# A change to a kernel

A Trainium2 kernel in Tile for eight cores. Each change is traced through the code before it is run; then its result is given, and at the end why.

## The inputs

From the reference program:

~~~python
kernel_name = 'mk_sandwich_d1_jaxref_r8_e8132b'
~~~

The reference program's inputs, by name, type and shape, before any split over the cores:

~~~text
L0_attn_hidden_states: bfloat16 [2, 512, 512]
L0_attn_in_proj_w: bfloat16 [18560, 512]
L0_attn_conv_w: bfloat16 [10240, 1, 4]
L0_attn_conv_b: bfloat16 [10240]
L0_attn_dt_bias: bfloat16 [128]
L0_attn_A_log: bfloat16 [128]
L0_attn_D: bfloat16 [128]
L0_attn_norm_w: bfloat16 [8192]
L0_attn_out_proj_w: bfloat16 [512, 8192]
L0_ffn_base_W: bfloat16 [512, 512]
L0_ffn_gate_W: bfloat16 [28, 512]
L0_ffn_lora_A: bfloat16 [28, 8, 512]
L0_ffn_lora_B: bfloat16 [28, 512, 8]
~~~

## The kernel

This version passes the check below.

~~~python
import concourse.bass as bass
import concourse.tile as tile
from concourse import mybir
ALL = ("core_a", "core_b", "hbm")
BF = mybir.dt.bfloat16
F32 = mybir.dt.float32
U32 = mybir.dt.uint32
AF = mybir.ActivationFunctionType
OP = mybir.AluOpType
GROUPS = [list(range(8))]
def input_shard_spec():
    return {
        "L0_attn_dt_bias": (ALL,),
        "L0_attn_A_log": (ALL,),
        "L0_attn_D": (ALL,),
        "L0_attn_norm_w": (ALL,),
        "L0_attn_out_proj_w": (None, ALL),
    }
def kernel(tc: tile.TileContext, ins: dict, outs: list) -> None:
    nc = tc.nc
    out = outs[0]
    x_in = ins["L0_attn_hidden_states"]
    W = ins["L0_attn_in_proj_w"]
    conv_w = ins["L0_attn_conv_w"]
    conv_b = ins["L0_attn_conv_b"]
    V, S, G, T, Y = nc.vector, nc.scalar, nc.gpsimd, nc.tensor, nc.sync
    EPS = 1e-5
    PE_CONV = {(0, 6), (0, 7), (0, 8), (0, 9), (1, 7), (1, 8), (1, 9)}
    ET = mybir.EngineType
    RS512 = 512.0 ** -0.5
    with (
        tc.sbuf_pool(name="const", bufs=1) as cp,
        tc.sbuf_pool(name="work", bufs=2) as wp,
        tc.sbuf_pool(name="w1", bufs=1) as w1,
        tc.sbuf_pool(name="w3", bufs=3) as w3,
        tc.sbuf_pool(name="w4", bufs=4) as w4,
        tc.psum_pool(name="psA", bufs=8) as psA,
        tc.manual_schedule(engines={ET.PE, ET.Activation, ET.DVE, ET.Pool}),
    ):
        pid = Y.partition_id()
        xt = [cp.tile([128, 4, 512], BF, name=f"xt{b}") for b in range(2)]
        def load_x(b, t0, n):
            S.dma_start(
                out=xt[b][:, t0 : t0 + n, :],
                in_=x_in[b, 128 * t0 : 128 * (t0 + n), :].rearrange("(t p) f -> p t f", p=128),
            )
        alog_bf = cp.tile([128, 16], BF, name="alog_bf")
        dtb_bf = cp.tile([128, 16], BF, name="dtb_bf")
        load_x(0, 0, 2)
        load_x(0, 2, 2)
        S.dma_start(out=alog_bf[:], in_=ins["L0_attn_A_log"][:].partition_broadcast(128))
        load_x(1, 0, 2)
        load_x(1, 2, 2)
        S.dma_start(out=dtb_bf[:], in_=ins["L0_attn_dt_bias"][:].partition_broadcast(128))
        WTdt = cp.tile([128, 4, 16], BF, name="WTdt")
        WTbc = cp.tile([128, 4, 256], BF, name="WTbc")
        WTx = cp.tile([128, 4, 1024], BF, name="WTx")
        WTg = cp.tile([128, 4, 1024], BF, name="WTg")
        def load_wg(q):
            Y.dma_start_transpose(
                out=WTg[:, :, 256 * q : 256 * q + 256],
                in_=W[bass.ds(pid * 1024 + 256 * q, 256), :],
            )
        load_wg(0)
        load_wg(1)
        load_wg(2)
        load_wg(3)
        Y.dma_start_transpose(out=WTbc[:, :, 0:128], in_=W[bass.ds(pid * 128 + 16384, 128), :])
        Y.dma_start_transpose(out=WTbc[:, :, 128:256], in_=W[bass.ds(pid * 128 + 17408, 128), :])
        Y.dma_start_transpose(out=WTdt[:], in_=W[bass.ds(pid * 16 + 18432, 16), :])
        cw_bf = cp.tile([128, 10, 4], BF, name="cw_bf")
        cb_bf = cp.tile([128, 10], BF, name="cb_bf")
        Y.dma_start(out=cw_bf[:, 8, :], in_=conv_w[bass.ds(pid * 128 + 8192, 128), 0, :])
        Y.dma_start(out=cw_bf[:, 9, :], in_=conv_w[bass.ds(pid * 128 + 9216, 128), 0, :])
        Y.dma_start(
            out=cw_bf[:, 0:8, :],
            in_=conv_w[bass.ds(pid * 1024, 1024), 0, :].rearrange("(c p) k -> p c k", p=128),
        )
        with nc.allow_non_contiguous_dma(reason="small per-channel vectors"):
            Y.dma_start(out=cb_bf[:, 8:9], in_=conv_b[bass.ds(pid * 128 + 8192, 128)].unsqueeze(1))
            Y.dma_start(out=cb_bf[:, 9:10], in_=conv_b[bass.ds(pid * 128 + 9216, 128)].unsqueeze(1))
            Y.dma_start(
                out=cb_bf[:, 0:8],
                in_=conv_b[bass.ds(pid * 1024, 1024)].rearrange("(c p) -> p c", p=128),
            )
        for q in range(4):
            Y.dma_start_transpose(
                out=WTx[:, :, 256 * q : 256 * q + 256],
                in_=W[bass.ds(pid * 1024 + (8192 + 256 * q), 256), :],
            )
        ones = cp.tile([128, 128], BF, name="ones")
        ident = cp.tile([128, 128], BF, name="ident")
        Um = cp.tile([128, 128], BF, name="Um")
        SL = cp.tile([128, 128], BF, name="SL")
        V.memset(ones[:], 1.0)
        mhalf = cp.tile([128, 4], F32, name="mhalf")
        V.memset(mhalf[:], -0.5)
        one_c = cp.tile([128, 1], F32, name="one_c")
        V.memset(one_c[:], 1.0)
        G.affine_select(out=ident[:], in_=ones[:], pattern=[[1, 128]], base=0, channel_multiplier=-1,
                        compare_op=OP.is_equal, fill=0.0)
        def rpow(dst, ms_ap, eps):
            p, n = dst.shape[0], dst.shape[1]
            tmp = wp.tile([128, 4], F32, name="rs_tmp", tag="rs_tmp")
            G.tensor_scalar(out=tmp[:p, 0:n], in0=ms_ap, scalar1=eps, scalar2=None, op0=OP.add)
            G.tensor_tensor(out=dst, in0=tmp[:p, 0:n], in1=mhalf[:p, 0:n], op=OP.pow)
        xT = [cp.tile([128, 4, 512], BF, name=f"xT{b}") for b in range(2)]
        ln_mv, ln_rs = {}, {}
        def ln_stats(b, ts):
            mv = cp.tile([128, len(ts), 2], F32, name=f"ln_mv{b}{ts[0]}")
            rs = cp.tile([128, len(ts)], F32, name=f"ln_rs{b}{ts[0]}")
            for u, t in enumerate(ts):
                st = wp.tile([128, 6], F32, name="ln_st", tag="ln_st")
                V.bn_stats(out=st[:], in_=xt[b][:, t, :])
                V.bn_aggr(out=mv[:, u, :], in_=st[:])
                ln_mv[b, t], ln_rs[b, t] = mv[:, u, :], rs[:, u : u + 1]
            rpow(rs[:], mv[:, :, 1], EPS)
        xh_t = {}
        def ln_norm(b, t):
            xh = wp.tile([128, 512], BF, name="xh", tag="xh")
            V.tensor_scalar(out=xh[:], in0=xt[b][:, t, :], scalar1=ln_mv[b, t][:, 0:1], scalar2=ln_rs[b, t],
                            op0=OP.subtract, op1=OP.mult)
            xh_t[b, t] = xh
        def ln_T(b, t, dve_evac=False):
            xh = xh_t[b, t]
            ps = psA.tile([128, 4, 128], BF, name="ps_xT", tag="A")
            for k in range(4):
                T.transpose(ps[:, k, :], xh[:, 128 * k : 128 * k + 128], ident[:])
            if dve_evac:
                V.tensor_copy(out=xT[b][:, :, 128 * t : 128 * t + 128], in_=ps[:])
            else:
                S.activation(xT[b][:, :, 128 * t : 128 * t + 128], ps[:], AF.Copy)
        cw = cp.tile([128, 10, 4], F32, name="cw")
        cb = cp.tile([128, 10], F32, name="cb")
        dtb = cp.tile([128, 16], F32, name="dtb")
        negA = cp.tile([128, 16], F32, name="negA")
        D_f = cp.tile([128, 8], F32, name="D_f")
        nw = cp.tile([128, 8], F32, name="nw")
        D_bf = cp.tile([128, 8], BF, name="D_bf")
        nw_bf = cp.tile([128, 8], BF, name="nw_bf")
        diag = {}
        for ct in range(6, 10):
            diag[ct] = cp.tile([128, 4, 128], BF, name=f"diag{ct}")
        def make_diag(ct):
            G.affine_select(out=diag[ct][:], in_=cw[:, ct, :].unsqueeze(2).to_broadcast([128, 4, 128]),
                            pattern=[[0, 4], [1, 128]], base=0, channel_multiplier=-1, compare_op=OP.is_equal, fill=0.0)
        z = w1.tile([128, 8, 16], F32, name="dt_z")
        nz = w1.tile([128, 8, 16], F32, name="dt_nz")
        dtl = w1.tile([128, 8, 16], F32, name="dt_l")
        dt = cp.tile([128, 8, 16], F32, name="dt")
        dtA = cp.tile([128, 8, 16], BF, name="dtA")
        ea = cp.tile([128, 3, 8, 16], F32, name="ea")
        wd = cp.tile([128, 8, 16], F32, name="wd")
        nUm = cp.tile([128, 128], BF, name="nUm")
        lsp = cp.tile([128, 2, 128], BF, name="lsp")
        sp = cp.tile([128, 3, 2, 128], BF, name="sp")
        rsd = w1.tile([128, 2, 128], F32, name="rsd")
        eaT = cp.tile([128, 128], BF, name="eaT")
        d_q = tc.dram_tile([16, 3, 8, 128], BF, name="d_q")
        d_c = tc.dram_tile([3, 128, 128], BF, name="d_c")
        d_e = tc.dram_tile([8, 2048], BF, name="d_e")
        FLOOR, BIG = -16.0, -29952.0
        dtAc = cp.tile([128, 128], BF, name="dtAc")
        Ll = cp.tile([128, 2, 8, 128], BF, name="Ll")
        Lr = cp.tile([128, 8, 4, 128], BF, name="Lr")
        hsel = cp.tile([128, 2], BF, name="hsel")
        rsel = cp.tile([128, 1], F32, name="rsel")
        def l_sel():
            idr = ident[:].rearrange("p (g r) -> p g r", r=32)
            with nc.allow_low_precision("sums of one 1 and zeros"):
                V.tensor_reduce(out=hsel[:], in_=idr[:, :, 4:10].rearrange("p g (c a) -> p c g a", c=2), op=OP.add,
                                axis=mybir.AxisListType.XY)
                V.tensor_reduce(out=rsel[:], in_=idr[:, :, 0:3], op=OP.add, axis=mybir.AxisListType.XY)
        def l_init():
            for g in range(4):
                r = slice(32 * g, 32 * g + 32)
                G.affine_select(out=Ll[r, 0, 0, :], in_=ones[r, :], pattern=[[1, 128]], base=54,
                                channel_multiplier=-6, compare_op=OP.is_ge, fill=0.0)
                G.affine_select(out=Ll[r, 0, 0, :], in_=Ll[r, 0, 0, :], pattern=[[-1, 128]], base=-49,
                                channel_multiplier=6, compare_op=OP.is_ge, fill=0.0)
                G.affine_select(out=Lr[r, 0, 0:2, :], in_=hsel[r, :].unsqueeze(2).to_broadcast([32, 2, 128]),
                                pattern=[[0, 2], [1, 128]], base=54, channel_multiplier=-6, compare_op=OP.is_ge,
                                fill=BIG)
        def l_rep1():
            V.tensor_scalar(out=Ll[:, 1, 0, :], in0=Ll[:, 0, 0, :], scalar1=rsel[:], scalar2=None, op0=OP.add)
            V.tensor_copy(out=Ll[:, 0, :, :], in_=Ll[:, 1, 0:1, :].to_broadcast([128, 8, 128]))
            V.tensor_copy(out=Ll[:, 1, 1:8, :], in_=Ll[:, 0, 1:8, :])
        def l_rep2():
            V.tensor_copy(out=Lr[:, 0, 2:4, :], in_=Lr[:, 0, 0:2, :])
            V.tensor_copy(out=Lr[:, 1:8, :, :], in_=Lr[:, 0:1, :, :].to_broadcast([128, 7, 4, 128]))
        def l_splits():
            V.tensor_copy(out=sp[:, 0, :, :], in_=psq_t[0][:, 0:2, :])
            V.tensor_tensor(out=rsd[:], in0=psq_t[0][:, 0:2, :], in1=sp[:, 0, :, :], op=OP.subtract)
            G.tensor_copy(out=sp[:, 1, :, :], in_=rsd[:])
            G.tensor_tensor(out=sp[:, 2, :, :], in0=rsd[:], in1=sp[:, 1, :, :], op=OP.subtract)
        def l_out():
            Y.dma_start(out=d_e.rearrange("t (h i) -> (t h) i", i=128), in_=eaT[:])
            Y.dma_start(out=d_c.rearrange("k p i -> p k i"), in_=sp[:, :, 0, :])
            for k in range(3):
                Y.dma_start(out=d_q[:, k, :, :].rearrange("h t j -> t h j"), in_=sp[:, k, 1, :])
        def l_in():
            for g in range(4):
                Y.dma_start(
                    out=Lr[32 * g : 32 * g + 3, 1:8, :, :].rearrange("k t h i -> k t (h i)"),
                    in_=d_c.rearrange("k (t g h) i -> g k t (h i)", g=4, h=4)[g, :, 1:8, :],
                )
                for u in range(2):
                    Y.dma_start(out=Ll[32 * g + 4 : 32 * g + 10, u, :, :].rearrange("r t j -> r (t j)"),
                                in_=d_q[4 * g + 2 * u : 4 * g + 2 * u + 2, :, :, :].rearrange("h k t j -> (h k) (t j)"))
        psq_t = {}
        def dt_mm():
            ps = psA.tile([128, 8, 16], F32, name="ps_dt", tag="A")
            for b in range(2):
                for t in range(4):
                    for k in range(4):
                        T.matmul(ps[:, 4 * b + t, :], lhsT=xT[b][:, k, 128 * t : 128 * t + 128], rhs=WTdt[:, k, :],
                                 start=(k == 0), stop=(k == 3))
            V.tensor_tensor(out=z[:], in0=ps[:], in1=dtb[:].unsqueeze(1).to_broadcast([128, 8, 16]), op=OP.add)
            V.scalar_tensor_tensor(out=nz[:], in0=z[:], scalar=-1.0, in1=z[:], op0=OP.mult, op1=OP.min)
        def dt_softplus():
            S.activation(nz[:], nz[:], AF.Exp)
            S.activation(dtl[:], nz[:], AF.Ln, bias=one_c[:])
        def dt_decay():
            V.scalar_tensor_tensor(out=dt[:], in0=z[:], scalar=0.0, in1=dtl[:], op0=OP.max, op1=OP.add)
            V.tensor_tensor(out=dtA[:], in0=dt[:], in1=negA[:].unsqueeze(1).to_broadcast([128, 8, 16]), op=OP.mult)
            V.tensor_scalar(out=nz[:], in0=dt[:], scalar1=1e-30, scalar2=None, op0=OP.max)
            S.activation(dtl[:], nz[:], AF.Ln)
            dl = dtl[:].rearrange("p a b -> p (a b)")
            G.tensor_copy(out=lsp[:, 0, :], in_=dl)
            G.tensor_tensor(out=lsp[:, 1, :], in0=dl, in1=lsp[:, 0, :], op=OP.subtract)
            V.tensor_scalar(out=dtAc[:], in0=dtA[:].rearrange("p a b -> p (a b)"), scalar1=FLOOR, scalar2=None,
                            op0=OP.max)
        def dt_cs():
            ps2 = psA.tile([128, 3, 128], F32, name="ps_cs", tag="A")
            for i, m in enumerate((Um, ones, SL)):
                T.matmul(ps2[:, i, :], lhsT=m[:], rhs=dtA[:].rearrange("p a b -> p (a b)"), start=True, stop=True)
            S.activation(ea[:].rearrange("p a b c -> p a (b c)"), ps2[:], AF.Exp)
            V.tensor_tensor(out=wd[:], in0=ea[:, 2, :, :], in1=dt[:], op=OP.mult)
            psq = psA.tile([128, 3, 128], F32, name="ps_q", tag="A")
            T.matmul(psq[:, 2, :], lhsT=dtA[:].rearrange("p a b -> p (a b)"), rhs=Um[:], start=True, stop=True)
            T.matmul(psq[:, 0, :], lhsT=dtAc[:], rhs=Um[:], start=True, stop=True)
            T.matmul(psq[:, 1, :], lhsT=dtAc[:], rhs=nUm[:], start=True, stop=False)
            T.matmul(psq[:, 1, :], lhsT=lsp[:, 0, :], rhs=ident[:], start=False, stop=False)
            T.matmul(psq[:, 1, :], lhsT=lsp[:, 1, :], rhs=ident[:], start=False, stop=True)
            S.activation(eaT[:], psq[:, 2, :], AF.Exp)
            psq_t[0] = psq
        xcm = [cp.tile([128, 10, 512], BF, name=f"xcm{b}") for b in range(2)]
        xtok = [cp.tile([128, 4, 1024], BF, name=f"xtok{b}") for b in range(2)]
        btok = [cp.tile([128, 4, 128], BF, name=f"btok{b}") for b in range(2)]
        NX = 4
        xraw = [cp.tile([128, 4 + 512], BF, name=f"xraw{i}") for i in range(NX)]
        for i in range(NX):
            V.memset(xraw[i][:, 0:4], 0.0)
        cnt = [0]
        pend = []
        def flush(n=0):
            while len(pend) > n:
                pend.pop(0)()
        def x_done(b, ct):
            if ct < 8:
                Y.dma_start_transpose(out=xtok[b][:, :, 128 * ct : 128 * ct + 128], in_=xcm[b][:, ct, :])
            elif ct == 8:
                Y.dma_start_transpose(out=btok[b][:], in_=xcm[b][:, 8, :])
        def proj_ct(b, ct, dve_first=False, dve_evac=False):
            ps = psA.tile([128, 512], F32, name="ps_x", tag="A")
            for k in range(4):
                w = WTx[:, k, 128 * ct : 128 * ct + 128] if ct < 8 else WTbc[:, k, 128 * (ct - 8) : 128 * (ct - 7)]
                T.matmul(ps[:], lhsT=w, rhs=xT[b][:, k, :], start=(k == 0), stop=(k == 3))
            if (b, ct) in PE_CONV:
                xr = xraw[cnt[0] % NX]
                cnt[0] += 1
                if dve_evac:
                    V.tensor_copy(out=xr[:, 4:], in_=ps[:])
                else:
                    S.activation(xr[:, 4:], ps[:], AF.Copy)
                def second():
                    ps2 = psA.tile([128, 512], F32, name="ps_c", tag="A")
                    for k in range(4):
                        T.matmul(ps2[:], lhsT=diag[ct][:, k, :], rhs=xr[:, 1 + k : 513 + k], start=(k == 0),
                                 stop=(k == 3))
                    S.activation(xcm[b][:, ct, :], ps2[:], AF.Silu, bias=cb[:, ct : ct + 1])
                    x_done(b, ct)
            else:
                acc = w4.tile([128, 512], F32, name="cacc", tag="cacc")
                if dve_first:
                    V.tensor_scalar(out=acc[:], in0=ps[:], scalar1=cw[:, ct, 3:4], scalar2=cb[:, ct : ct + 1],
                                    op0=OP.mult, op1=OP.add)
                else:
                    S.activation(acc[:], ps[:], AF.Identity, bias=cb[:, ct : ct + 1], scale=cw[:, ct, 3:4])
                for k in (2, 1, 0):
                    s = 3 - k
                    V.scalar_tensor_tensor(out=acc[:, s:], in0=ps[:, : 512 - s], scalar=cw[:, ct, k : k + 1],
                                           in1=acc[:, s:], op0=OP.mult, op1=OP.add)
                def second():
                    S.activation(xcm[b][:, ct, :], acc[:], AF.Silu)
                    x_done(b, ct)
            pend.append(second)
        gt = [cp.tile([128, 4, 1024], BF, name=f"gt{b}") for b in range(2)]
        def proj_gate(b, t, h):
            ps = psA.tile([128, 512], F32, name="ps_g", tag="A")
            for k in range(4):
                T.matmul(ps[:], lhsT=xT[b][:, k, 128 * t : 128 * t + 128], rhs=WTg[:, k, 512 * h : 512 * h + 512],
                         start=(k == 0), stop=(k == 3))
            S.activation(gt[b][:, t, 512 * h : 512 * h + 512], ps[:], AF.Silu)
        diagD = cp.tile([128, 8, 128], BF, name="diagD")
        WoT = cp.tile([128, 8, 512], BF, name="WoT")
        part = xT
        Rt, xdt, GTmt, Mt, yst, vt, vTt, rrt, zt, dect, state, Lt = ({} for _ in range(12))
        bt = lambda i: (i // 4, i % 4)
        def make_R(i):
            b, t = bt(i)
            Rt[i] = wp.tile([128, 16, 128], BF, name="R", tag="M")
            G.affine_select(out=Rt[i][:], in_=dtA[:, i, :].unsqueeze(2).to_broadcast([128, 16, 128]),
                            pattern=[[0, 16], [1, 128]], base=0, channel_multiplier=-1, compare_op=OP.is_ge, fill=0.0)
        def xv(i):
            b, t = bt(i)
            return xtok[b][:, t, :].rearrange("p (h d) -> p h d", d=64)
        def make_xd(i, eng):
            xdt[i] = w3.tile([128, 16, 64], BF, name="xd", tag="xd")
            eng.tensor_tensor(out=xdt[i][:], in0=xv(i), in1=wd[:, i, :].unsqueeze(2).to_broadcast([128, 16, 64]),
                              op=OP.mult)
        def make_xs(i, eng):
            eng.tensor_tensor(out=xv(i), in0=xv(i), in1=dt[:, i, :].unsqueeze(2).to_broadcast([128, 16, 64]),
                              op=OP.mult)
        def make_dec(i):
            b, t = bt(i)
            if t in (1, 2):
                dect[i] = w1.tile([128, 1024], BF, name="dec", tag="dec")
                for h in range(2):
                    hs = slice(512 * h, 512 * h + 512)
                    G.tensor_tensor(out=dect[i][:, hs].rearrange("p (h d) -> p h d", d=64),
                                    in0=state[i - 1][:, hs].rearrange("p (h d) -> p h d", d=64),
                                    in1=ea[:, 1, i, 8 * h : 8 * h + 8].unsqueeze(2).to_broadcast([128, 8, 64]),
                                    op=OP.mult)
        def do_GT(i):
            b, t = bt(i)
            tok = slice(128 * t, 128 * t + 128)
            ps = psA.tile([128, 128], F32, name="ps_G", tag="A")
            T.matmul(ps[:], lhsT=xcm[b][:, 8, tok], rhs=xcm[b][:, 9, tok], start=True, stop=True)
            GTmt[i] = wp.tile([128, 128], BF, name="GTm", tag="GTm")
            V.tensor_tensor(out=GTmt[i][:], in0=ps[:], in1=Um[:], op=OP.mult)
            Mt[i] = wp.tile([128, 16, 128], BF, name="M", tag="M")
        def do_L0(i, q):
            ps = psA.tile([128, 4, 128], F32, name="ps_L", tag="A")
            T.matmul(ps[:], lhsT=SL[:], rhs=Rt[i][:, 4 * q : 4 * q + 4, :], start=True, stop=True)
            Lt[i, q] = ps
        def do_L(i):
            for g in range(4):
                Lt[i, g] = psA.tile([128, 4, 128], F32, name="ps_L", tag="A")
            for u in range(2):
                for g in range(4):
                    r = slice(32 * g, 32 * g + 32)
                    T.matmul(Lt[i, g][:, 2 * u : 2 * u + 2, :], lhsT=Ll[r, u, i, :], rhs=Lr[r, i, 2 * u : 2 * u + 2, :],
                             start=True, stop=True, tile_position=(32 * g, 0))
        Ls = {}
        def do_E(i, q):
            if i < 2:
                if q == 0:
                    both = wp.tile([128, 16, 128], BF, name="L0", tag="CE")
                    Ls[i, 0], Ls[i, 1] = both[:, 0:8, :], both[:, 8:16, :]
            elif q % 2 == 0:
                Ls[i, q // 2] = wp.tile([128, 8, 128], BF, name="L", tag="L")[:]
            d = 4 * (q % 2)
            S.activation(Ls[i, q // 2][:, d : d + 4, :], Lt[i, q][:], AF.Exp)
        def do_M(i, j):
            src = Ls[i, j]
            V.tensor_tensor(out=Mt[i][:, 8 * j : 8 * j + 8, :], in0=src,
                            in1=GTmt[i][:].unsqueeze(1).to_broadcast([128, 8, 128]), op=OP.mult)
        eaB, CEt = {}, {}
        def load_eaB(i):
            k = len(eaB) % 2
            eaB[i] = WTg[:, :, 512 * k : 512 * k + 512]
            Y.dma_start(out=eaB[i], in_=d_e[i, :].rearrange("(q c) -> q c", q=4).partition_broadcast(128))
        def do_CE(i, lo, hi, eng):
            b, t = bt(i)
            if t == 0:
                return
            if i not in CEt:
                CEt[i] = wp.tile([128, 16, 128], BF, name="CE", tag="CE")
            tok = slice(128 * t, 128 * t + 128)
            eng.tensor_tensor(
                out=CEt[i][:, 4 * lo : 4 * hi, :].rearrange("p (q h) i -> p q h i", h=4),
                in0=eaB[i][:, lo:hi, :].rearrange("p q (h i) -> p q h i", h=4),
                in1=xcm[b][:, 9, tok].unsqueeze(1).unsqueeze(1).to_broadcast([128, hi - lo, 4, 128]), op=OP.mult)
        pss_t = {}
        def do_s(i, h):
            b, t = bt(i)
            if t == 3:
                return
            ps = psA.tile([128, 512], F32, name="ps_s", tag="A")
            T.matmul(ps[:], lhsT=btok[b][:, t, :], rhs=xdt[i][:, 8 * h : 8 * h + 8, :], start=True, stop=True)
            pss_t[i, h] = ps
        def do_Sn(i, h):
            b, t = bt(i)
            if t == 3:
                return
            if h == 0:
                state[i] = wp.tile([128, 1024], BF, name="Sn", tag="Sn")
            hs = slice(512 * h, 512 * h + 512)
            if t > 0:
                V.tensor_tensor(out=state[i][:, hs], in0=pss_t[i, h][:], in1=dect[i][:, hs], op=OP.add)
            else:
                V.tensor_copy(out=state[i][:, hs], in_=pss_t[i, h][:])
        psy_t = {}
        def do_y(i, h):
            b, t = bt(i)
            tok = slice(128 * t, 128 * t + 128)
            ps = psA.tile([128, 512], F32, name="ps_y", tag="A")
            for c in range(4):
                ct = 4 * h + c
                T.matmul(ps[:, 128 * c : 128 * c + 128], lhsT=xcm[b][:, ct, tok], rhs=diagD[:, ct, :],
                         start=(c == 0), stop=False, skip_group_check=True)
            for hh in range(8):
                hd = 8 * h + hh
                T.matmul(ps[:, 64 * hh : 64 * hh + 64], lhsT=Mt[i][:, hd, :], rhs=xv(i)[:, hd, :],
                         start=False, stop=(hh == 7 and t == 0), skip_group_check=True)
            for hh in range(8 if t else 0):
                hd = 8 * h + hh
                T.matmul(ps[:, 64 * hh : 64 * hh + 64], lhsT=CEt[i][:, hd, :],
                         rhs=state[i - 1][:, 64 * hd : 64 * hd + 64], start=False, stop=(hh == 7),
                         skip_group_check=True)
            psy_t[i, h] = ps
        def do_v(i, h):
            b, t = bt(i)
            if h == 0:
                vt[i] = wp.tile([128, 1024], BF, name="v", tag="v")
            V.tensor_tensor(out=vt[i][:, 512 * h : 512 * h + 512], in0=psy_t[i, h][:],
                            in1=gt[b][:, t, 512 * h : 512 * h + 512], op=OP.mult)
        pst_t = {}
        def do_T(i):
            if i < 4:
                vTt[i] = wp.tile([128, 8, 128], BF, name="vT", tag="vT")
                Y.dma_start_transpose(out=vTt[i][:], in_=vt[i][:])
                return
            ps = psA.tile([128, 8, 128], BF, name="ps_t", tag="A")
            for c in range(8):
                T.transpose(ps[:, c, :], vt[i][:, 128 * c : 128 * c + 128], ident[:])
            pst_t[i] = ps
            vTt[i] = wp.tile([128, 8, 128], BF, name="vT", tag="vT")
        def do_evac(i):
            if i < 4:
                return
            S.activation(vTt[i][:], pst_t[i][:], AF.Copy)
        def do_T_half(i, h):
            if h == 0:
                vTt[i] = wp.tile([128, 8, 128], BF, name="vT", tag="vT")
            ps = psA.tile([128, 4, 128], BF, name="ps_t", tag="A")
            for c in range(4):
                T.transpose(ps[:, c, :], vt[i][:, 512 * h + 128 * c : 512 * h + 128 * c + 128], ident[:])
            if h == 0:
                S.activation(vTt[i][:, 0:4, :], ps[:], AF.Copy)
            else:
                V.tensor_copy(out=vTt[i][:, 4:8, :], in_=ps[:])
        ss_t = {}
        def do_sq(i):
            ss_t[i] = wp.tile([128, 1], F32, name="ss", tag="ss")
            sq = w1.tile([128, 1024], BF, name="sq", tag="sq")
            S.activation(sq[:], vt[i][:], AF.Square, scale=1.0 / 32.0, accum_out=ss_t[i][:])
        def do_rr(i):
            rrt[i] = wp.tile([128, 1], F32, name="rr", tag="rr")
            rpow(rrt[i][:], ss_t[i][:], EPS)
        def do_out(i, half):
            if half == 0:
                zt[i] = psA.tile([128, 512], F32, name="ps_z", tag="A")
            for c in range(4 * half, 4 * half + 4):
                T.matmul(zt[i][:], lhsT=vTt[i][:, c, :], rhs=WoT[:, c, :], start=(c == 0), stop=(c == 7))
        def do_part(i):
            b, t = bt(i)
            S.activation(part[b][:, t, :], zt[i][:], AF.Copy, scale=rrt[i][:])
        baseT = cp.tile([128, 4, 512], BF, name="baseT")
        GAT = cp.tile([128, 4, 256], BF, name="GAT")
        gw = cp.tile([28, 512], BF, name="gw")
        lb = cp.tile([128, 4, 224], BF, name="lb")
        lbT = cp.tile([112, 2, 512], BF, name="lbT")
        GR = ((0, 0, 4), (1, 0, 4))
        xown = [cp.tile([16 * m, 512], BF, name=f"xown{g}") for g, (_, _, m) in enumerate(GR)]
        xoc = [cp.tile([16 * m, 512], BF, name=f"xoc{g}") for g, (_, _, m) in enumerate(GR)]
        iota_u = cp.tile([128, 28], mybir.dt.int32, name="iota_u")
        iota_f = cp.tile([128, 28], F32, name="iota_f")
        def ffn_loads():
            Y.dma_start_transpose(out=GAT[:, :, 0:224], in_=ins["L0_ffn_lora_A"][:, :, :].rearrange("e r d -> (e r) d"))
            Y.dma_start(out=gw[:], in_=ins["L0_ffn_gate_W"][:, :])
            lbv = ins["L0_ffn_lora_B"][:, :, :].rearrange("e (c p) r -> p c e r", p=128)
            for c in range(4):
                Y.dma_start(out=lb[:, c, :].rearrange("p (e r) -> p e r", r=8), in_=lbv[:, c, :, :])
            for g, (b, t0, m) in enumerate(GR):
                for u in range(m):
                    Y.dma_start(out=xown[g][16 * u : 16 * u + 16, :],
                                in_=x_in[b, bass.ds(pid * 16 + 128 * (t0 + u), 16), :])
        wsum = cp.tile([128, 16], F32, name="wsum")
        bsum = cp.tile([128, 4], F32, name="bsum")
        def scale_wo(ct):
            V.tensor_scalar(out=WoT[:, ct, :], in0=WoT[:, ct, :], scalar1=nw[:, ct : ct + 1], scalar2=None,
                            op0=OP.mult, op1=OP.add, accum_out=wsum[:, ct : ct + 1])
        def center_wo(cts):
            if 0 in cts:
                V.tensor_scalar(out=wsum[:, 8:16], in0=wsum[:, 0:8], scalar1=1.0 / 512.0, scalar2=None, op0=OP.mult)
            for ct in cts:
                V.tensor_scalar(out=WoT[:, ct, :], in0=WoT[:, ct, :], scalar1=wsum[:, 8 + ct : 9 + ct],
                                scalar2=None, op0=OP.subtract)
        lbs = {}
        def ffn_prep_g():
            ps = psA.tile([128, 4, 32], BF, name="ps_gw", tag="A")
            for k in range(4):
                T.transpose(ps[:, k, 0:28], gw[:, 128 * k : 128 * k + 128], ident[:28, :28])
            S.activation(GAT[:, :, 224:252], ps[:, :, 0:28], AF.Copy)
        def ffn_prep_t():
            for j in range(2):
                ps = psA.tile([128, 4, 128], BF, name="ps_lb", tag="A")
                for c in range(4):
                    T.transpose(ps[:112, c, :], lb[:, c, 112 * j : 112 * j + 112], ident[:])
                sm = wp.tile([112, 1], F32, name="lbs", tag="lbs")
                S.activation(lbT[:, j, :], ps[:112].rearrange("p c o -> p (c o)"), AF.Copy, accum_out=sm[:])
                lbs[j] = sm
        def ffn_prep_c():
            for j in range(2):
                sm = lbs[j]
                V.tensor_scalar(out=sm[:], in0=sm[:], scalar1=1.0 / 512.0, scalar2=None, op0=OP.mult)
                V.tensor_scalar(out=lbT[:, j, :], in0=lbT[:, j, :], scalar1=sm[:], scalar2=None, op0=OP.subtract)
        btree = {}
        def ffn_prep_b():
            n, src = 256, baseT
            tree = wp.tile([128, 4, 256], F32, name="tree", tag="M")
            while n >= 16:
                G.tensor_tensor(out=tree[:, :, 0:n], in0=src[:, :, 0:n], in1=src[:, :, n : 2 * n], op=OP.add)
                n, src = n // 2, tree
            btree[0] = tree
        def ffn_prep_b2():
            V.tensor_reduce(out=bsum[:], in_=btree[0][:, :, 0:16], op=OP.add, axis=mybir.AxisListType.X)
            V.tensor_scalar(out=bsum[:], in0=bsum[:], scalar1=1.0 / 512.0, scalar2=None, op0=OP.mult)
            G.tensor_tensor(out=baseT[:], in0=baseT[:], in1=bsum[:].unsqueeze(2).to_broadcast([128, 4, 512]),
                            op=OP.subtract)
        def xown_prep(g):
            n = 16 * GR[g][2]
            st = wp.tile([64, 6], F32, name="xo_st", tag="xo_st")
            mv = wp.tile([64, 2], F32, name="xo_mv", tag="xo_mv")
            V.bn_stats(out=st[:n], in_=xown[g][:])
            V.bn_aggr(out=mv[:n], in_=st[:n])
            V.tensor_scalar(out=xoc[g][:], in0=xown[g][:], scalar1=mv[:n, 0:1], scalar2=None, op0=OP.subtract)
        sel = cp.tile([128, 112], BF, name="sel")
        rx = [WTx[:, i // 2, 512 * (i % 2) : 512 * (i % 2) + 512] for i in range(8)]
        red = {}
        rx0 = WTx[:].rearrange("p k c -> p (k c)")[:, 0:2048].rearrange("p (t f) -> p t f", t=4)
        opened = {}
        def open_send0():
            S.activation(rx0[:, 0, 0:1], vTt[3][:, 0, 0:1], AF.Copy)
            cm = tc.collective(replica_groups=GROUPS, shared_outs=[rx0], sems=1)
            opened[0] = (cm, cm.__enter__())
        def send0():
            cm, cc = opened.pop(0)
            (recv,) = cc.sems
            inc = cc.remote_dma_broadcast_einops(rx0, part[0][:], remote_sem=recv,
                                                 rearrange="R (S q) t f -> S (R q) t f")
            cc.wait_inc(recv, inc, acquire=[rx0])
            cm.__exit__(None, None, None)
        def open_send(i):
            cm = tc.collective(replica_groups=GROUPS, shared_outs=[rx[i]], sems=1)
            opened[i] = (cm, cm.__enter__())
        def send(i):
            b, t = bt(i)
            cm, cc = opened.pop(i)
            (recv,) = cc.sems
            inc = cc.remote_dma_broadcast_einops(rx[i], part[b][:, t, :], remote_sem=recv,
                                                 rearrange="R (S q) f -> S (R q) f")
            cc.wait_inc(recv, inc, acquire=[rx[i]])
            cm.__exit__(None, None, None)
        def do_red(i):
            b, t = bt(i)
            g = b
            _, t0, m = GR[g]
            u = t - t0
            if u == 0:
                red[g] = psA.tile([16 * m, 512], F32, name="ps_red", tag="A")
            T.matmul(red[g][:], lhsT=sel[:, 48 - 16 * u : 48 - 16 * u + 16 * m], rhs=rx[i], start=(u == 0),
                     stop=(u == m - 1))
        fin = [cp.tile([16 * m, 512], BF, name=f"fin{g}") for g, (_, _, m) in enumerate(GR)]
        every = xt
        def gather(g):
            b, t0, m = GR[g]
            dst = every[b][:, t0 : t0 + m, :]
            with tc.collective(replica_groups=GROUPS, shared_outs=[dst], sems=1) as cc:
                (recv,) = cc.sems
                inc = cc.remote_dma_broadcast_einops(dst, fin[g][:], remote_sem=recv,
                                                     repeat="R (t q) f -> S (R q) t f", sizes={"q": 16})
                cc.wait_inc(recv, inc, acquire=[dst])
            Y.dma_start(out=out[b, 128 * t0 : 128 * (t0 + m), :].rearrange("(t p) f -> p t f", p=128), in_=dst)
        class Tail:
            def __init__(self, g):
                self.g, self.n = g, 16 * GR[g][2]
                self.w = {k: cp.tile([self.n, 1], F32, name=f"{k}_{g}") for k in
                          ("ms1", "rs1", "ms2", "rs2", "e3", "ms3", "s3", "df", "ex", "p0")}
            def tl(self, name, shape, dt):
                return cp.tile(shape, dt, name=f"{name}_{self.g}")
            def sqacc(self, src, dst):
                j = w1.tile([128, 1024], BF, name="sq", tag="sq")
                S.activation(j[: self.n, 0:512], src, AF.Square, scale=RS512, accum_out=dst)
            def s1(self):
                w = self.w
                self.sqacc(red[self.g][:], w["ms1"][:])
                rpow(w["rs1"][:], w["ms1"][:], EPS)
            def s2a(self):
                w, n = self.w, self.n
                self.x1c = w1.tile([64, 512], BF, name="x1c", tag="x1c")
                V.scalar_tensor_tensor(out=self.x1c[:n], in0=red[self.g][:], scalar=w["rs1"][:], in1=xoc[self.g][:],
                                       op0=OP.mult, op1=OP.add)
                self.sqacc(self.x1c[:n], w["ms2"][:])
            def s2(self):
                w, n = self.w, self.n
                ps = psA.tile([128, 4, n], BF, name="ps_x2", tag="A")
                for k in range(4):
                    T.transpose(ps[:, k, :], self.x1c[:n, 128 * k : 128 * k + 128], ident[:n, :n])
                self.x2T = self.tl("x2T", [128, 4, n], BF)
                V.tensor_copy(out=self.x2T[:], in_=ps[:])
                rpow(w["rs2"][:], w["ms2"][:], EPS)
                G.tensor_scalar(out=w["e3"][:], in0=w["ms2"][:], scalar1=EPS, scalar2=EPS, op0=OP.add, op1=OP.mult)
            def s3(self):
                n = self.n
                self.psg = psA.tile([n, 32], F32, name="ps_lg", tag="A")
                self.psr = psA.tile([n, 256], F32, name="ps_r", tag="A")
                for ps, lo, hi in ((self.psg, 224, 252), (self.psr, 0, 224)):
                    for k in range(4):
                        T.matmul(ps[:, 0 : hi - lo], lhsT=self.x2T[:, k, :], rhs=GAT[:, k, lo:hi], start=(k == 0),
                                 stop=(k == 3))
            def s3b(self):
                self.psb = psA.tile([self.n, 512], F32, name="ps_b", tag="A")
                for k in range(4):
                    T.matmul(self.psb[:], lhsT=self.x2T[:, k, :], rhs=baseT[:, k, :], start=(k == 0), stop=False)
            def s4a(self):
                w, n = self.w, self.n
                self.m8, self.i8 = self.tl("m8", [n, 8], F32), self.tl("i8", [n, 8], U32)
                self.if8, self.q0, self.q1 = (self.tl("if8", [n, 8], F32), self.tl("q0", [n, 28], F32),
                                              self.tl("q1", [n, 28], F32))
                lg = self.psg[:, 0:28]
                V.max(out=self.m8[:], in_=lg)
                V.tensor_tensor(out=w["df"][:], in0=self.m8[:, 1:2], in1=self.m8[:, 0:1], op=OP.subtract)
                S.activation(w["ex"][:], w["df"][:], AF.Exp, scale=w["rs2"][:])
                V.max_index(out=self.i8[:], in_max=self.m8[:], in_values=lg)
                V.tensor_copy(out=self.if8[:], in_=self.i8[:])
                for q, j in ((self.q0, 0), (self.q1, 1)):
                    V.tensor_scalar(out=q[:], in0=iota_f[:n], scalar1=self.if8[:, j : j + 1], scalar2=None,
                                    op0=OP.is_equal)
            def s4b(self):
                w, n = self.w, self.n
                V.tensor_scalar(out=w["p0"][:], in0=w["ex"][:], scalar1=0.5, scalar2=0.5, op0=OP.mult, op1=OP.add)
                V.scalar_tensor_tensor(out=self.q0[:], in0=self.q1[:], scalar=w["ex"][:], in1=self.q0[:],
                                       op0=OP.mult, op1=OP.add)
                V.reciprocal(out=w["p0"][:], in_=w["p0"][:])
                self.hg = self.tl("hg", [n, 224], BF)
                V.scalar_tensor_tensor(out=self.hg[:].rearrange("p (e r) -> p e r", r=8),
                                       in0=self.psr[:, 0:224].rearrange("p (e r) -> p e r", r=8), scalar=w["p0"][:],
                                       in1=self.q0[:].unsqueeze(2).to_broadcast([n, 28, 8]), op0=OP.mult, op1=OP.mult)
            def s5(self):
                n = self.n
                psh = psA.tile([112, 2, n], BF, name="ps_h", tag="A")
                for j in range(2):
                    T.transpose(psh[:, j, :], self.hg[:, 112 * j : 112 * j + 112], ident[:n, :n])
                self.hT = self.tl("hT", [112, 2, n], BF)
                V.tensor_copy(out=self.hT[:], in_=psh[:])
            def s6(self):
                for j in range(2):
                    T.matmul(self.psb[:], lhsT=self.hT[:, j, :], rhs=lbT[:, j, :], start=False, stop=(j == 1))
                self.x1f = w1.tile([64, 512], F32, name="x1f", tag="x1f")
                V.scalar_tensor_tensor(out=self.x1f[: self.n], in0=red[self.g][:], scalar=self.w["rs1"][:],
                                       in1=xown[self.g][:], op0=OP.mult, op1=OP.add)
                self.sqacc(self.psb[:], self.w["ms3"][:])
                rpow(self.w["s3"][:], self.w["ms3"][:], self.w["e3"][:])
            def s7(self):
                V.scalar_tensor_tensor(out=fin[self.g][:], in0=self.psb[:], scalar=self.w["s3"][:],
                                       in1=self.x1f[: self.n], op0=OP.mult, op1=OP.add)
        eA = cp.tile([128, 16], F32, name="eA")
        warm = cp.tile([128, 512], BF, name="warm")
        V.memset(warm[:], 0.0)
        def keep_warm(n):
            ps = psA.tile([128, 512], F32, name="ps_w", tag="A")
            for _ in range(n):
                T.matmul(ps[:], lhsT=warm[:, 0:128], rhs=warm[:], start=True, stop=True)
        keep_warm(11)
        S.activation(eA[:], alog_bf[:], AF.Exp)
        ln_stats(0, (0,))
        ln_stats(0, (1,))
        ln_norm(0, 0)
        ln_T(0, 0)
        ln_stats(0, (2, 3))
        ln_norm(0, 1)
        ln_T(0, 1)
        proj_gate(0, 0, 0)
        ln_norm(0, 2)
        ln_norm(0, 3)
        ln_T(0, 2)
        ln_T(0, 3)
        G.affine_select(out=Um[:], in_=ones[:], pattern=[[1, 128]], base=0, channel_multiplier=-1,
                        compare_op=OP.is_ge, fill=0.0)
        G.affine_select(out=SL[:], in_=ones[:], pattern=[[-1, 128]], base=0, channel_multiplier=1,
                        compare_op=OP.is_gt, fill=0.0)
        V.tensor_scalar(out=nUm[:], in0=Um[:], scalar1=-1.0, scalar2=None, op0=OP.mult)
        G.iota(iota_u[:], pattern=[[1, 28]], base=0, channel_multiplier=0)
        proj_gate(0, 0, 1)
        ln_stats(1, (0, 1))
        ln_stats(1, (2, 3))
        l_sel()
        l_init()
        proj_gate(0, 1, 0)
        ln_norm(1, 0)
        ln_norm(1, 1)
        ln_T(1, 0)
        ln_T(1, 1)
        proj_gate(0, 1, 1)
        for t in (2, 3):
            ln_norm(1, t)
            ln_T(1, t)
        V.tensor_copy(out=iota_f[:], in_=iota_u[:])
        V.memset(sel[:], 0.0)
        with nc.allow_low_precision("sums of one 1 and seven 0"):
            V.tensor_reduce(out=sel[:, 48:64], in_=ident[:].rearrange("p (r q) -> p q r", q=16), op=OP.add,
                            axis=mybir.AxisListType.X)
        V.tensor_copy(out=dtb[:], in_=dtb_bf[:])
        V.tensor_scalar(out=negA[:], in0=eA[:], scalar1=-1.0, scalar2=None, op0=OP.mult)
        V.tensor_copy(out=cw[:], in_=cw_bf[:])
        V.tensor_copy(out=cb[:], in_=cb_bf[:])
        make_diag(8)
        make_diag(9)
        with nc.allow_non_contiguous_dma(reason="small per-channel vectors"):
            dv = ins["L0_attn_D"][:].rearrange("(c two) -> two c", two=2)
            G.dma_start(out=D_bf[0:64, :], in_=dv[0, :].partition_broadcast(64))
            G.dma_start(out=D_bf[64:128, :], in_=dv[1, :].partition_broadcast(64))
            G.dma_start(out=nw_bf[:], in_=ins["L0_attn_norm_w"][:].rearrange("(c p) -> p c", p=128))
        dt_mm()
        dt_softplus()
        proj_ct(0, 8, dve_evac=True)
        proj_ct(0, 9, dve_evac=True)
        dt_decay()
        make_R(0)
        make_R(1)
        proj_ct(0, 0, dve_first=True)
        dt_cs()
        l_rep1()
        l_rep2()
        l_splits()
        l_out()
        l_in()
        proj_ct(0, 1, dve_first=True)
        proj_ct(0, 2, dve_first=True)
        for q in range(4):
            do_L0(0, q)
            do_E(0, q)
        for q in range(4):
            do_L0(1, q)
            do_E(1, q)
        flush(2)
        G.tensor_copy(out=nw[:], in_=nw_bf[:])
        G.tensor_copy(out=D_f[:], in_=D_bf[:])
        make_diag(7)
        make_diag(6)
        gates = [(b, t, h) for h in range(2) for b in range(2) for t in range(4) if b or t > 1]
        seq = ("g X03 P07 X04 g P06 X05 g P18 X10 P19 X11 g P17 X12 g X13 X14 g X15 g X16 g g g g g").split()
        nwo = [0]
        for item in seq:
            if item == "g":
                proj_gate(*gates.pop(0))
                if len(gates) == 5:
                    load_eaB(1)
                continue
            b, ct = int(item[1]), int(item[2])
            proj_ct(b, ct, dve_evac=False)
            flush(3)
            if item == "X03":
                Y.dma_start_transpose(out=baseT[:], in_=ins["L0_ffn_base_W"][:, :])
                Y.dma_start_transpose(out=WoT[:], in_=ins["L0_attn_out_proj_w"][:, :])
            if item in ("X13", "X14", "X15", "X16"):
                scale_wo(nwo[0])
                scale_wo(nwo[0] + 1)
                nwo[0] += 2
            if item == "X03":
                for c in range(8):
                    G.affine_select(out=diagD[:, c, :], in_=D_f[:, c : c + 1].to_broadcast([128, 128]),
                                    pattern=[[1, 128]], base=0, channel_multiplier=-1, compare_op=OP.is_equal,
                                    fill=0.0)
            if item == "X05":
                ffn_loads()
            if item == "X10":
                ffn_prep_b()
            if item == "X11":
                ffn_prep_b2()
            if item == "P17":
                for i in range(3):
                    make_xd(i, G)
                make_xs(0, G)
                make_xs(1, G)
            if item == "X16":
                for i in range(2):
                    do_GT(i)
                    do_M(i, 0)
                    do_M(i, 1)
        flush(0)
        load_eaB(2)
        P0, P1 = Tail(0), Tail(1)
        POOL = {2: [4], 3: [5, 6]}
        NEXT = {1: 3, 2: 5, 3: 6, 5: 7}
        for i in range(7):
            n = i + 1
            if i == 1:
                ffn_prep_g()
            if i > 0:
                do_evac(i - 1)
            if n < 7:
                do_CE(n, 2, 4, G)
            if i == 5:
                send0()
            if i == 6:
                send(4)
            if i > 4:
                open_send(i - 1)
            if i > 0:
                do_GT(n)
                do_L(n)
            if i == 0:
                center_wo(range(8))
            do_s(i, 0)
            do_s(i, 1)
            do_Sn(i, 0)
            do_Sn(i, 1)
            if i == 6:
                for j in range(4):
                    do_red(j)
                P0.s1()
                do_CE(7, 0, 4, V)
                P0.s2a()
            if i > 0:
                for q in range(4):
                    do_E(n, q)
                do_M(n, 0)
                do_sq(i - 1)
                do_rr(i - 1)
            make_dec(n)
            do_y(i, 0)
            do_v(i, 0)
            if i > 0:
                do_M(n, 1)
            do_y(i, 1)
            do_v(i, 1)
            if i < 4:
                do_T(i)
            if n < 7:
                do_CE(n, 0, 2, V)
            if n in NEXT:
                load_eaB(NEXT[n])
            if i == 6:
                P0.s2()
            if i == 3:
                ffn_prep_t()
            if i > 0:
                do_out(i - 1, 0)
                do_out(i - 1, 1)
                do_part(i - 1)
            if i == 6:
                P0.s3()
                P0.s4a()
            if i == 4:
                open_send0()
            for k in POOL.get(i, []):
                make_xd(k, G)
            if i >= 4:
                do_T(i)
            if i in (1, 2):
                xown_prep(i - 1)
            if i == 4:
                ffn_prep_c()
        send(5)
        open_send(6)
        do_evac(6)
        do_sq(6)
        do_rr(6)
        P0.s4b()
        do_y(7, 0)
        do_v(7, 0)
        P0.s5()
        P0.s3b()
        P0.s6()
        do_out(6, 0)
        do_y(7, 1)
        do_v(7, 1)
        do_T_half(7, 0)
        do_out(6, 1)
        P0.s7()
        do_sq(7)
        do_part(6)
        do_T_half(7, 1)
        send(6)
        open_send(7)
        do_out(7, 0)
        do_out(7, 1)
        do_rr(7)
        do_part(7)
        send(7)
        gather(0)
        for j in range(4, 7):
            do_red(j)
        keep_warm(6)
        do_red(7)
        P1.s1()
        keep_warm(9)
        P1.s2a()
        P1.s2()
        keep_warm(2)
        P1.s3()
        P1.s4a()
        P1.s3b()
        P1.s4b()
        keep_warm(2)
        P1.s5()
        P1.s6()
        P1.s7()
        gather(1)
~~~

## The check

Each version is built for the chip and then run in the instruction-level simulator with its race detector on. The run must end, and the outputs must be finite and agree with the reference within bounds. A version can fail by a data race, a semaphore race, a deadlock, NaN or inf, wrong values, a read of memory that it has not written, or a refusal by the build. The simulator fills memory that was never written with NaN and refuses most reads of bytes that still belong to an earlier tile. Tile gives a tile its slot at its first write; tiles of one tag take their slots in the order in which the code first writes them, while other ready work may be reordered; a deadlock over slots is found when the kernel is built. The race detector takes semaphore waits and drains, with what follows from them, as order. Queue order serves between TensorE's matmuls and transposes, except in the row-tile case below; on another engine it does not order a compute instruction's write after an earlier compute instruction's read, whatever the distance. It also counts as data races, when nothing orders them, two engines on one PSUM bank and 32-partition quadrant, reads included; two matmuls from different row tiles of one tiling mode into one bank and quadrant; and two Pool instructions in which different Q7 cores both read or both write the same 16 partitions, the cores being counted from each operand's start partition. A wait on an engine's compute instruction covers its earlier compute instructions. Most reads of SBUF or PSUM bytes last written under another tensor's name are refused, padding included.

## Change 1, to the kernel above

~~~diff
--- before.py
+++ after.py
@@ -736,8 +736,6 @@
         l_rep1()
         l_rep2()
         l_splits()
-        l_out()
-        l_in()
         proj_ct(0, 1, dve_first=True)
         proj_ct(0, 2, dve_first=True)
         for q in range(4):
@@ -753,7 +751,6 @@
         make_diag(6)
         gates = [(b, t, h) for h in range(2) for b in range(2) for t in range(4) if b or t > 1]
         seq = ("g X03 P07 X04 g P06 X05 g P18 X10 P19 X11 g P17 X12 g X13 X14 g X15 g X16 g g g g g").split()
-        nwo = [0]
         for item in seq:
             if item == "g":
                 proj_gate(*gates.pop(0))
@@ -766,16 +763,24 @@
             if item == "X03":
                 Y.dma_start_transpose(out=baseT[:], in_=ins["L0_ffn_base_W"][:, :])
                 Y.dma_start_transpose(out=WoT[:], in_=ins["L0_attn_out_proj_w"][:, :])
-            if item in ("X13", "X14", "X15", "X16"):
-                scale_wo(nwo[0])
-                scale_wo(nwo[0] + 1)
-                nwo[0] += 2
+            if item in ("X10", "X11"):
+                i = int(item[2])
+                do_GT(i)
+                do_M(i, 0)
+                do_M(i, 1)
+            if item in ("P17", "X12"):
+                for ct in range(4):
+                    scale_wo(ct + 4 * (item == "X12"))
+            if item == "X13":
+                center_wo(range(8))
             if item == "X03":
                 for c in range(8):
                     G.affine_select(out=diagD[:, c, :], in_=D_f[:, c : c + 1].to_broadcast([128, 128]),
                                     pattern=[[1, 128]], base=0, channel_multiplier=-1, compare_op=OP.is_equal,
                                     fill=0.0)
-            if item == "X05":
+            if item == "X11":
+                l_out()
+                l_in()
                 ffn_loads()
             if item == "X10":
                 ffn_prep_b()
@@ -786,11 +791,6 @@
                     make_xd(i, G)
                 make_xs(0, G)
                 make_xs(1, G)
-            if item == "X16":
-                for i in range(2):
-                    do_GT(i)
-                    do_M(i, 0)
-                    do_M(i, 1)
         flush(0)
         load_eaB(2)
         P0, P1 = Tail(0), Tail(1)
@@ -813,8 +813,6 @@
             if i > 0:
                 do_GT(n)
                 do_L(n)
-            if i == 0:
-                center_wo(range(8))
             do_s(i, 0)
             do_s(i, 1)
             do_Sn(i, 0)
~~~

### Trace

1. The hunks in order.
 - `l_out()` and `l_in()` leave the place after `l_splits()`: eaT and sp to d_e, d_c and d_q, then to Lr and Ll.
 - `nwo = [0]` goes.
 - `scale_wo` moves from X13..X16 to P17 (ct 0..3) and X12 (ct 4..7): WoT, wsum. `center_wo(range(8))` moves to X13.
 - `do_GT(i)`, `do_M(i, 0)`, `do_M(i, 1)` for i = 0, 1 move from X16 to X10 and X11, placed above the X10 and X11 `ffn_prep` calls: tags "GTm", "M", psA tag "A".
 - `l_out`, `l_in` and `ffn_loads` now run at X11, the last moved from X05: GAT, gw, lb, xown.
 - The old `center_wo` at i = 0 of the main loop goes.

2. The moved spill and reload. Does any reader of d_e now come before its write? `gates` has 6 entries per h, 12 in all. In `seq` the g items fall: one at the start, one after X04, after X05, after X11, after X12, after X14, after X15, then five at the end, 12 in all. `len(gates) == 5` holds after the seventh, the g after X15. `load_eaB(1)` runs there, after X11, so d_e is written first in code and Tile adds the dependency. Closed.

3. Readers of Lr and Ll: `do_L(n)` is under `if i > 0`, so its first call is n = 2 in the main loop, past X11. The sources sp and eaT are `cp` tiles with one name each and no later writer. `l_in` writes Lr rows 32g..32g+2 for blocks 1:8 after `l_rep2` wrote them. Closed.

4. `ffn_loads` readers: `ffn_prep_g` at i == 1, `ffn_prep_t` at i == 3, `xown_prep` at i == 1 and 2, and GAT and xown in the tails. All come later than X11. Closed.

5. `scale_wo` and `center_wo`. WoT is transposed in at X03, before P17; `G.tensor_copy(out=nw[:], ...)` precedes the loop. `ct + 4 * (item == "X12")` gives 0..3 and then 4..7. At X13 `wsum[:, 0:8]` is wholly written, since P17 and X12 precede X13. The first use of WoT by a matmul is `do_out(0, 0)` at i == 1. The values are those of the old order. Nothing refers to `nwo` any more. Closed.

6. Inputs of the moved `do_GT(0)`. xcm[0][:, 8] and [:, 9] come from the `second()` of (0, 8) and (0, 9). By `flush(2)` pend held 8, 9, 0, 1, 2, so the first three ran; both channels are written. `Ls[0, 0]`, `Ls[1, 0]` and their other halves come from `do_E` before the loop; Um is built early. `int(item[2])` gives 0 for X10 and 1 for X11. "GTm" has two slots and holds i = 0 and 1. The operands are present.

7. Tag "M" in pool `wp`, bufs=2. Its users are R (`make_R`), tree (`ffn_prep_b`) and M (`do_GT`). In the old order the first writes were R0, R1, tree (X10), M0 and M1 (X16), M2 and on. Tree took R0's slot, M0 took R1's, and M1 took tree's after `ffn_prep_b2` at X11 had finished with it on DVE, well ahead of X16.

8. The new order inside one trip of the loop: `if item in ("X10", "X11")` stands above `if item == "X10": ffn_prep_b()` and above the `ffn_prep_b2()` at X11. So X10 first writes M0, then tree; X11 first writes M1 and then calls `ffn_prep_b2`. The tag order is R0, R1, M0, tree, M1.

9. Slots by hand. R0 is last read by `do_L0(0, 3)` and R1 by `do_L0(1, 3)`, both before the loop, so both slots come free. M0 takes one, written by `V.tensor_tensor(out=Mt[i][...])`. Tree takes the other, written on Pool by `G.tensor_tensor(out=tree[...])`. M1 then needs a third slot while only two exist. Can either be free at that point?

10. Tree's slot. Its last accessor is `V.tensor_reduce(out=bsum[:], in_=btree[0][:, :, 0:16], ...)` in `ffn_prep_b2`, on DVE. M1's first write, the `V.tensor_tensor` of `do_M(1, 0)`, is also on DVE and stands before it. `tc.manual_schedule(engines={ET.PE, ET.Activation, ET.DVE, ET.Pool})` names DVE, so its instructions keep the order of the code. The Trainium skill states that the VectorE queue is strict FIFO, so the reduce cannot overtake an instruction waiting at the head. The write of M1 waits for the release of tree, and that release waits for a reduce behind the write.

11. M0's slot. Its readers are the matmuls `lhsT=Mt[i][:, hd, :]` of `do_y(0, 0)` and `do_y(0, 1)` in the main loop. On PE these stand after the projections of X12..X16, whose PSUM tiles DVE must read: for instance (1, 2) is not in PE_CONV, so its three `V.scalar_tensor_tensor` instructions follow M1's write on DVE. `do_y(0, 0)` also reads `state` neighbours and xtok values made later, and ps slots of tag "A" (8) must be freed through DVE. In particular diagD and `make_xs(0, G)` aside, PE's eight "A" slots cannot turn over past that point without DVE.

12. A correction to step 11: at i = 0 t is 0, so `do_y` reads no state. The DVE dependence still holds, through the cacc chains of X12..X16 that free PSUM; M0's release remains after M1's write either way. Five conv tiles (X12 to X16) each need DVE to be released, and further "A" tiles for the P17 second pass, gates, `do_s(0)` and `do_y(0)` must fit beside them. `do_s(0, 0)` and `do_s(0, 1)` are freed only by `V.tensor_copy` in `do_Sn`, also behind. Those seven stuck tiles leave one slot, and `do_y(0, 0)`'s tile, freed by `do_v` on DVE, takes it; `do_y(0, 1)` then has none. M0 is not released.

13. Could the reduce be moved ahead as ready work? Its input is complete on Pool without M1, but the order on DVE is declared manual, so the freedom to reorder does not apply there.

14. Weighing. The moves of the spill, the loads and the WoT scaling all close. The move of `do_M` above `ffn_prep_b2` makes tag "M" ask for three live tiles with two slots, and both releases lie behind the waiting DVE instruction. This is certain on every schedule that keeps DVE's order, and it is met while the kernel is built, before any value is computed. The forecast is a deadlock over slots, the residual doubt being how strictly the manual order is held.

Verdict before the run: it deadlocks (chance of passing: 4 in 100).

### Result

The version deadlocked.

~~~text
concourse.bass_interp.DeadlockException: Deadlock detected!
Tile M_727 (needed by I-728, InstTensorTensor from kernel.py::367) is waiting for a slot of tag 'M' (without tag= or offset=, a tile's tag is its name) of pool 'work' (bufs=2); all of that tag's slots are held by M_689, tree_692.
Tile ps_g_903 (needed by I-904, InstMatmult from kernel.py::302) is waiting for a slot of tag 'A' of pool 'psA' (bufs=8); all of that tag's slots are held by ps_g_872, ps_g_891, ps_g_897, ps_x_790, ps_x_816, ps_x_837, ps_x_860, ps_x_879.
If the tiles on a line above must be live at the same time, raise bufs= for their tag or give some of them another tag.
Core 0, ins I-729, InstTensorTensor from kernel.py::367 deadlocked waiting for instruction I-728, InstTensorTensor from kernel.py::367 to start in instruction I-729
Core 0, ins I-761, InstTensorReduce from kernel.py::529 deadlocked waiting for instruction I-729, InstTensorTensor from kernel.py::367 to start in instruction I-761
Core 0, ins I-762, InstTensorScalarPtr from kernel.py::530 deadlocked waiting for instruction I-761, InstTensorReduce from kernel.py::529 to complete in instruction I-762
Core 0, ins I-763, InstTensorTensor from kernel.py::531 deadlocked waiting for instruction I-762, InstTensorScalarPtr from kernel.py::530 to complete in instruction I-763
Core 0, ins I-778, InstTensorScalarPtr from kernel.py::493 deadlocked waiting for instruction I-762, InstTensorScalarPtr from kernel.py::530 to start in instruction I-778
Core 0, ins I-779, InstTensorScalarPtr from kernel.py::493 deadlocked waiting for instruction I-778, InstTensorScalarPtr from kernel.py::493 to start in instruction I-779
Core 0, ins I-780, InstTensorScalarPtr from kernel.py::493 deadlocked waiting for instruction I-779, InstTensorScalarPtr from kernel.py::493 to start in instruction I-780
Core 0, ins I-783, InstTensorTensor from kernel.py::320 deadlocked waiting for instruction I-763, InstTensorTensor from kernel.py::531 to start in instruction I-783
[cut]
~~~

## Trying a fix

Step 10 found this fault. M_727 is M1, whose first write I-728 at line 367 waits on slots held by M_689 (M0) and tree_692; I-761 at line 529 is the reduce queued behind it. The repair must put `ffn_prep_b2()` before `do_M(1, 0)` on DVE.

~~~diff
--- before.py
+++ after.py
@@ -764,9 +764,4 @@
                 Y.dma_start_transpose(out=baseT[:], in_=ins["L0_ffn_base_W"][:, :])
                 Y.dma_start_transpose(out=WoT[:], in_=ins["L0_attn_out_proj_w"][:, :])
-            if item in ("X10", "X11"):
-                i = int(item[2])
-                do_GT(i)
-                do_M(i, 0)
-                do_M(i, 1)
             if item in ("P17", "X12"):
                 for ct in range(4):
@@ -787,4 +782,9 @@
             if item == "X11":
                 ffn_prep_b2()
+            if item in ("X10", "X11"):
+                i = int(item[2])
+                do_GT(i)
+                do_M(i, 0)
+                do_M(i, 1)
             if item == "P17":
                 for i in range(3):
~~~

Tag "M" is again first written as R0, R1, tree, M0, M1, with the reduce ahead of M1 on DVE, so two slots suffice. The reduce waits only for Pool's sums and the `baseT` load, both earlier. M2 takes M0's slot after `do_y(0, 1)`, as before the change. No buffer is added. The residual risk is a fault in the moved spill, loads or `WoT` scaling that the deadlock hid; their orders close in code. Chance of passing: 89 in 100.

The patched version passed the check.

The run confirms that the lines work together; the patched version was not run on a chip. The patch cures the fault and keeps `do_GT` and `do_M` at X10 and X11, but M1 waits for Pool's sums, as it did before the change. "The repair must" is too strong: the message also offers more bufs or another tag, both untested. "The reduce waits only for" omits earlier DVE instructions, M0's writes among them, and the slot that `tree` takes from R.

## Why change 1 failed

The deciding rule comes from the check's text and the code: tiles of one tag get their slots at their first writes, in code order, and an engine named in `manual_schedule` keeps its order. On such an engine, a last reader behind the write that waits for its slot cannot release it unless another holder's slot of that tag comes free first. Before the change M0 and M1 were written at X16, after the reduce at X11.

On a chip. The build stops while the instructions are being ordered, so no program exists and nothing reaches a chip.

The trace in hindsight. Steps 7 to 10 decided it, and they hold.

Step 11, "PE's eight "A" slots cannot turn over past that point without DVE", is too broad: the gates after X11, X12 and X14 are evacuated by Activation and are not among the holders.

Step 12, "Those seven stuck tiles leave one slot, and `do_y(0, 0)`'s tile, freed by `do_v` on DVE, takes it", is false: the message shows five ps_x and three ps_g holding all eight, with a further gate waiting. Likely Activation stalls at X12's Silu, run by `flush(3)` at X15, so PE stops before `do_s`. M0's slot stays held all the same.

The doubt in step 14 about manual order is settled for DVE here. The patched version shows that the moved spill, loads and `WoT` scaling pass the check.

To carry over. When first writes are moved among tiles sharing a tag, replay the slot order in code order and check that at least one holder's last accesses can finish without the next first write or anything queued behind it on a manually ordered engine; here the reader to put ahead was the reduce in `ffn_prep_b2`.
